# A change to a kernel

A Trainium2 kernel in Tile for eight cores. Each change is traced through the code before it is run; then its result is given, and at the end why.

## The inputs

From the reference program:

~~~python
kernel_name = 'mk_hybrid_d1_jaxref_r8_485be2'
~~~

The reference program's inputs, by name, type and shape, before any split over the cores:

~~~text
L0_attn_a_x: bfloat16 [16, 256, 128]
L0_attn_a_w_qkv: bfloat16 [128, 384]
L0_attn_a_w_out: bfloat16 [128, 128]
L0_attn_a_head_scales: bfloat16 [8]
L0_attn_b_Wq: bfloat16 [128, 128]
L0_attn_b_Wk: bfloat16 [128, 128]
L0_attn_b_Wv: bfloat16 [128, 128]
L0_ffn_Wr: bfloat16 [8, 128]
L0_ffn_br: bfloat16 [8]
L0_ffn_W1: bfloat16 [8, 512, 128]
L0_ffn_b1: bfloat16 [8, 512]
L0_ffn_W2: bfloat16 [8, 128, 512]
L0_ffn_b2: bfloat16 [8, 128]
L0_ffn_gamma: bfloat16 [128]
L0_ffn_beta: bfloat16 [128]
~~~

## The kernel

This version passes the check below.

~~~python
import concourse.bass as bass
from concourse import mybir
F32 = mybir.dt.float32
BF = mybir.dt.bfloat16
U32 = mybir.dt.uint32
ALU = mybir.AluOpType
ACT = mybir.ActivationFunctionType
AX = mybir.AxisListType
P = 128
LEAD = 12.0
PIN = False
def input_shard_spec():
    return {"L0_attn_a_x": (("core_a", "core_b", "hbm"), None, None)}
class Buf:
    def __init__(self, make=None, bank=False, ap=None):
        self.make, self.bank, self.ap = make, bank, ap
        self.slot = None
        self.writers, self.readers = [], []
        self.left = 0
    def __getitem__(self, k):
        return self.ap[k]
class Node:
    __slots__ = ("cost", "fn", "deps", "outs", "w", "r", "cp", "bias", "n", "end", "eng", "cols", "wait")
LAT = {"T": 0.17, "A": 0.22, "D": 0.13, "P": 0.18, "S": 1.0}
class Plan:
    def __init__(self, banks):
        self.nodes, self.banks, self.bias = [], banks, 0.0
        self.direct = None
    def op(self, cost, fn, r=(), w=(), acc=False):
        n = Node()
        n.cost, n.fn, n.w, n.r = cost, fn, w, r
        if self.direct is not None:
            self.direct(n)
            return
        n.deps, n.outs, n.bias, n.n = set(), [], self.bias, len(self.nodes)
        for t in r:
            n.deps.update(t.writers)
        for t in w:
            if acc and t.writers:
                n.deps.add(t.writers[0])
            else:
                n.deps.update(t.writers)
                n.deps.update(t.readers)
        for t in r:
            t.readers.append(n)
        for t in w:
            t.writers.append(n)
        for t in {id(t): t for t in (*r, *w)}.values():
            t.left += 1
        n.deps.discard(n)
        self.nodes.append(n)
    def order(self):
        for n in self.nodes:
            for d in n.deps:
                d.outs.append(n)
            n.wait = len(n.deps)
        for n in reversed(self.nodes):
            own = min(c / 1950.0 if e == "T" else c for e, c in n.cost.items())
            lat = max(LAT[e] for e in n.cost)
            n.cp = own + max([lat + o.cp for o in n.outs], default=0.0)
        free = {e: 0.0 for e in "TADPS"}
        ready = {e: [] for e in "TADPS"}
        avail = {}
        ticks = {}
        used = [None] * self.banks
        out = []
        def push(n):
            avail[n] = max([d.end + (LAT[d.eng] if d.eng != e0 else min(LAT[d.eng], 0.13 if d.eng != "T" else 0.0))
                            for d in n.deps for e0 in (next(iter(n.cost)),)], default=0.0)
            for e in n.cost:
                ready[e].append(n)
        for n in self.nodes:
            if n.wait == 0:
                push(n)
        now, left, running = 0.0, len(self.nodes), []
        while left:
            progress = False
            for e in "TADPS":
                if free[e] > now + 1e-9:
                    continue
                best = None
                for n in ready[e]:
                    if avail[n] > now + 1e-9:
                        continue
                    need = sum(1 for t in n.w if t.bank and t.slot is None)
                    if need > used.count(None):
                        continue
                    if best is None or n.cp + n.bias > best.cp + best.bias:
                        best = n
                if best is None:
                    continue
                n = best
                for x in n.cost:
                    ready[x].remove(n)
                for t in n.w:
                    if t.bank and t.slot is None:
                        t.slot = used.index(None)
                        used[t.slot] = t
                c = n.cost[e]
                if e == "T":
                    k = int(now / 3.41)
                    f = 1950.0 if ticks.get(k - 1, 0) >= 3060 else 1200.0
                    ticks[k] = ticks.get(k, 0) + c
                    c = c / f
                n.eng, n.end = e, now + c
                free[e] = n.end
                out.append((now, len(out), n))
                running.append(n)
                left -= 1
                progress = True
            if progress:
                continue
            nxt = min([free[e] for e in "TADPS" if free[e] > now + 1e-9] +
                      [avail[n] for e in "TADPS" for n in ready[e] if avail[n] > now + 1e-9] +
                      [n.end for n in running], default=None)
            now = max(now, nxt)
            for n in [n for n in running if n.end <= now + 1e-9]:
                running.remove(n)
                for o in n.outs:
                    o.wait -= 1
                    if o.wait == 0:
                        push(o)
                for t in {id(t): t for t in (*n.r, *n.w)}.values():
                    t.left -= 1
                    if t.left == 0 and t.bank and t.slot is not None:
                        used[t.slot] = None
        self.span = max(n.end for n in self.nodes)
        return out
def kernel(tc, ins, outs):
    nc = tc.nc
    out = outs[0]
    x_d = ins["L0_attn_a_x"]
    NB = 2
    nc.scalar.preload_act_table_set("natural_log_exp_and_others")
    with (
        tc.sbuf_pool(name="const", bufs=1) as cp,
        tc.sbuf_pool(name="work", bufs=1) as wp,
        tc.psum_pool(name="ps", bufs=1) as ps,
    ):
        plan = Plan(8)
        op = plan.op
        serial = [0]
        engines = {"T": nc.tensor, "A": nc.scalar, "D": nc.vector, "P": nc.gpsimd, "S": nc.sync}
        def sb(shape, dt, name):
            return Buf(ap=cp.tile(shape, dt, name=name))
        def rot(shape, dt, tag, bufs):
            return Buf(make=lambda: wp.tile(shape, dt, name=tag, tag=tag, bufs=bufs))
        def bank(shape, dt):
            t = Buf(bank=True)
            t.make = lambda: ps.tile(shape, dt, name="bank", tag=f"bank{t.slot}")
            return t
        def emit(n):
            for t in n.w:
                if t.ap is None:
                    t.ap = t.make()
            if PIN:
                seen = len(nc.cur_bb.bb.instructions)
            n.fn(n.eng)
            if PIN:
                pin(n.eng, seen)
        last = {}
        def pin(e, seen):
            for i in nc.cur_bb.bb.instructions[seen:]:
                if e != "S" and e in last and last[e].engine == i.engine:
                    tc.add_manual_dep(i, last[e].name,
                                      mybir.DependencyInfo(mybir.DependencyClass.NoSync, mybir.DependencyReason.DATA),
                                      reason="order")
                last[e] = i
        def pe(cols, fn, r, w, acc=False):
            op({"T": cols}, lambda e: fn(), r, w, acc)
        def dve(us, fn, r, w):
            op({"D": us}, lambda e: fn(nc.vector), r, w)
        def act(us, fn, r, w):
            op({"A": us}, lambda e: fn(nc.scalar), r, w)
        def pool(us, fn, r, w):
            op({"P": us}, lambda e: fn(nc.gpsimd), r, w)
        def dma(us, fn, r, w):
            op({"S": us}, lambda e: fn(nc.sync), r, w)
        def copy(dst, src, n, r, w, half=False):
            def go(e):
                if e == "A":
                    nc.scalar.copy(out=dst(), in_=src())
                else:
                    nc.vector.tensor_copy(out=dst(), in_=src())
            op({"A": n / 1200.0 + 0.052, "D": n / (1920.0 if half else 960.0) + 0.065}, go, r, w)
        x_bf = [sb([P, 2, P], BF, f"x_bf{b}") for b in range(NB)]
        for b in range(NB):
            nc.sync.dma_start(out=x_bf[b][:], in_=x_d[b].rearrange("(t p) d -> p t d", p=P))
        hs = sb([P, 8], BF, "hs")
        wqkv = sb([P, 384], BF, "wqkv")
        nc.scalar.dma_start(out=wqkv[:], in_=ins["L0_attn_a_w_qkv"][:, :])
        nc.scalar.dma_start(out=hs[:], in_=ins["L0_attn_a_head_scales"][:].partition_broadcast(P))
        ident = sb([P, P], BF, "ident")
        shift = sb([P, P], BF, "shift")
        nc.gpsimd.memset(ident[:], 0.0)
        nc.gpsimd.affine_select(out=ident[:], in_=ident[:], compare_op=ALU.not_equal, fill=1.0,
                                base=0, pattern=[[-1, P]], channel_multiplier=1)
        nc.gpsimd.affine_select(out=shift[:], in_=ident[:], compare_op=ALU.not_equal, fill=-1.0,
                                base=-127, pattern=[[0, P]], channel_multiplier=1)
        w1r = [sb([P, 4, 512], BF, f"w1r{h}") for h in range(2)]
        w1full = cp.tile([P, 8, 512], BF, name="w1T")
        w1T = [Buf(ap=w1full[:, e, :]) for e in range(8)]
        w2T = [sb([P, 4, 4, P], BF, f"w2T{h}") for h in range(2)]
        wr_n = sb([8, P], BF, "wr_n")
        br_n = sb([8, 1], BF, "br_n")
        b2_n = sb([8, P], BF, "b2_n")
        nc.gpsimd.dma_start(out=wr_n[:], in_=ins["L0_ffn_Wr"][:, :])
        nc.gpsimd.dma_start(out=br_n[:], in_=ins["L0_ffn_br"][:].unsqueeze(1))
        nc.gpsimd.dma_start(out=w1full[127:128, :, :], in_=ins["L0_ffn_b1"][:, :].unsqueeze(0))
        for h in range(2):
            e4 = slice(4 * h, 4 * h + 4)
            nc.sync.dma_start_transpose(out=w1r[h][:].rearrange("p e f -> p (e f)"),
                                        in_=ins["L0_ffn_W1"][e4].rearrange("e f d -> (e f) d"))
        wout = sb([P, P], BF, "wout")
        nc.scalar.dma_start(out=wout[:], in_=ins["L0_attn_a_w_out"][:, :])
        x_pr = sb([P, NB, 2, P], BF, "x_pr")
        nc.scalar.dma_start(out=x_pr[:], in_=x_d.rearrange("b (p t) d -> p b t d", t=2))
        wb_n = sb([P, 3, P], BF, "wb_n")
        for h in range(2):
            e4 = slice(4 * h, 4 * h + 4)
            nc.sync.dma_start_transpose(out=w2T[h][:].rearrange("p c e d -> p c (e d)"),
                                        in_=ins["L0_ffn_W2"][e4].rearrange("e d f -> (e d) f"))
        nc.gpsimd.dma_start(out=b2_n[:], in_=ins["L0_ffn_b2"][:, :])
        gam = sb([P, P], BF, "gam")
        bet = sb([P, P], BF, "bet")
        nc.sync.dma_start(out=bet[:], in_=ins["L0_ffn_beta"][:].partition_broadcast(P))
        for i, k in enumerate(("Wq", "Wk", "Wv")):
            nc.sync.dma_start(out=wb_n[:, i, :], in_=ins["L0_attn_b_" + k][:, :])
        nc.sync.dma_start(out=gam[:], in_=ins["L0_ffn_gamma"][:].partition_broadcast(P))
        for t, us in [(x_bf[0], 2.6), (x_bf[1], 0.7), (hs, 0.1), (wqkv, 0.4), (wr_n, 0.1), (br_n, 0.0), (wout, 0.2),
                      (x_pr, 0.4), (w1r[0], 1.8), (w1r[1], 1.8), (w2T[0], 1.8), (w2T[1], 1.8)] + \
                [(b2_n, 0.1), (bet, 0.2), (wb_n, 0.9), (gam, 0.3)]:
            op({"S": us}, lambda e: None, (), (t,))
        cmask = sb([P, P], BF, "cmask")
        eps = sb([P, 1], F32, "eps")
        dirs = sb([P, 8, 3], F32, "dirs")
        nc.vector.memset(eps[:], 1e-5)
        s3 = 1.0 / (3.0 ** 0.5)
        for j in range(3):
            dv = dirs[:].rearrange("p (a m z) j -> p a m z j", m=2, z=1 << (2 - j))
            for m in range(2):
                nc.vector.memset(dv[:, :, m, :, j], (2 * m - 1) * s3)
        nc.gpsimd.memset(cmask[:], 1.0)
        nc.gpsimd.affine_select(out=cmask[:], in_=cmask[:], compare_op=ALU.is_ge, fill=0.0,
                                base=0, pattern=[[1, P]], channel_multiplier=-1)
        va = [sb([P, 2, 8, 17], BF, f"va_{b}") for b in range(NB)]
        vb = [sb([P, 2, 16, 9], BF, f"vb_{b}") for b in range(NB)]
        ya = [[sb([P, 2, P], BF, f"ya_{b}_{l}") for l in range(2)] for b in range(NB)]
        wrep = [[sb([P, 2, 4, 32], BF, f"wrep_{b}_{l}") for l in range(2)] for b in range(NB)]
        wqa = sb([P, 2, 4, 2, 16], BF, "wqa")
        wqb = sb([P, 4, 4, 4, 8], BF, "wqb")
        nc.vector.memset(wqa[:], 0.0)
        for b in range(NB):
            nc.gpsimd.memset(va[b][:, :, :, 16:17], 1.0)
            nc.gpsimd.memset(ya[b][0][:, :, 127:128], 1.0)
        iota8 = sb([P, 2, 8], F32, "iota8")
        for e in range(8):
            nc.gpsimd.memset(iota8[:, :, e:e + 1], float(e))
        for b in range(NB):
            nc.gpsimd.memset(wrep[b][0][:], 0.0)
        nc.gpsimd.memset(wqb[:], 0.0)
        for b in range(NB):
            nc.gpsimd.memset(vb[b][:, :, :, 8:9], 1.0)
            nc.gpsimd.memset(ya[b][1][:, :, 127:128], 1.0)
            nc.gpsimd.memset(wrep[b][1][:], 0.0)
        op({"P": 3.0}, lambda e: None, (), (ident, cmask, shift))
        x1 = [sb([P, 2, P], F32, f"x1_{b}") for b in range(NB)]
        x2 = [sb([P, 2, P], F32, f"x2_{b}") for b in range(NB)]
        x3 = [sb([P, 2, P], F32, f"x3_{b}") for b in range(NB)]
        xo = [sb([P, 2, P], BF, f"xo_{b}") for b in range(NB)]
        ind = sb([P, 32], BF, "ind")
        wbT = sb([P, 3, P], BF, "wbT")
        wrT = sb([P, 2, 8], BF, "wrT")
        def prep_wqa():
            wq_v = wqkv[:, 0:128].rearrange("p (h d) -> p h d", d=16)
            pr = sb([P, 8, 3], F32, "pr")
            prs = sb([P, 8], F32, "prs")
            wq4 = wqkv[:, 0:128].rearrange("p (i v d) -> p i v d", v=2, d=16)
            pr4 = pr[:].rearrange("p (i v) d -> p i v d", v=2)
            dve(0.1, lambda v: v.tensor_tensor(out=pr[:], in0=wq_v[:, :, 0:3], in1=dirs[:], op=ALU.mult),
                (wqkv,), (pr,))
            dve(0.1, lambda v: v.tensor_reduce(out=prs[:], in_=pr[:], axis=AX.X, op=ALU.add), (pr,), (prs,))
            dve(0.1, lambda v: v.scalar_tensor_tensor(out=prs[:], in0=prs[:], scalar=4.0, in1=hs[:], op0=ALU.mult,
                                                      op1=ALU.mult), (prs, hs), (prs,))
            dve(0.1, lambda v: v.tensor_tensor(out=pr[:], in0=dirs[:], in1=prs[:].unsqueeze(2).to_broadcast([P, 8, 3]),
                                               op=ALU.mult), (prs,), (pr,))
            for v in range(2):
                pool(0.17, lambda g, v=v: g.tensor_copy(out=wqa[:, v, :, v, 3:16], in_=wq4[:, :, v, 3:16]),
                     (wqkv,), (wqa,))
            for v in range(2):
                dve(0.08, lambda d, v=v: d.tensor_tensor(out=wqa[:, v, :, v, 0:3], in0=wq4[:, :, v, 0:3],
                                                         in1=pr4[:, :, v, :], op=ALU.add), (wqkv, pr), (wqa,))
        def prep_router():
            wr_a = sb([8, P], F32, "wr_a")
            wr127 = sb([8, 1], F32, "wr127")
            wr_hl = sb([8, 2, P], BF, "wr_hl")
            pool(0.1, lambda v: v.tensor_copy(out=wr127[:], in_=wr_n[:, 127:128]), (wr_n,), (wr127,))
            pool(0.3, lambda v: v.tensor_scalar(out=wr_a[:], in0=wr_n[:], scalar1=wr127[:], scalar2=None,
                                                op0=ALU.subtract), (wr_n, wr127), (wr_a,))
            pool(0.1, lambda v: v.tensor_copy(out=wr_a[:, 127:128], in_=br_n[:]), (br_n,), (wr_a,))
            pool(0.2, lambda v: v.tensor_copy(out=wr_hl[:, 0, :], in_=wr_a[:]), (wr_a,), (wr_hl,))
            pool(0.3, lambda v: v.tensor_tensor(out=wr_hl[:, 1, :], in0=wr_a[:], in1=wr_hl[:, 0, :], op=ALU.subtract),
                 (wr_a, wr_hl), (wr_hl,))
            dve(0.2, lambda v: v.tensor_reduce(out=ind[:], in_=ident[:].rearrange("p (j e) -> p e j", j=4), axis=AX.X,
                                               op=ALU.max), (ident,), (ind,))
            pw = bank([P, 2, 8], BF)
            def go():
                for i in range(2):
                    nc.tensor.transpose(pw[:, i, :], wr_hl[:, i, :], ident[0:8, 0:8])
            pe(128, go, (wr_hl, ident), (pw,))
            dve(0.08, lambda v: v.tensor_copy(out=wrT[:], in_=pw[:]), (pw,), (wrT,))
        def prep_w1():
            for e in range(8):
                pb = bank([P, 512], F32)
                pe(512, lambda e=e, pb=pb: nc.tensor.matmul(pb[:], lhsT=shift[:], rhs=w1r[e // 4][:, e % 4, :],
                                                            start=True, stop=True), (w1r[e // 4], shift), (pb,))
                copy(lambda e=e: w1T[e][0:127, :], lambda pb=pb: pb[0:127, :], 512, (pb,), (w1T[e],))
        def prep_wb():
            pb = bank([P, 3, P], BF)
            def go():
                for i in range(3):
                    nc.tensor.transpose(pb[:, i, :], wb_n[:, i, :], ident[:])
            pe(384, go, (wb_n, ident), (pb,))
            copy(lambda: wbT[:], lambda: pb[:], 384, (pb,), (wbT,), half=True)
            pq = wbT[:, 0, :].rearrange("p (i v d) -> p i v d", v=4, d=8)
            for v in range(4):
                pool(0.15, lambda g, v=v: g.tensor_copy(out=wqb[:, v, :, v, :], in_=pq[:, :, v, :]), (wbT,), (wqb,))
        def ln_stats(b, src, name):
            st = sb([P, 2, 6], F32, f"st{name}")
            mv = sb([P, 2, 2], F32, f"mv{name}")
            rs = sb([P, 2], F32, f"rs{name}")
            def s(v):
                for t in range(2):
                    v.bn_stats(out=st[:, t, :], in_=src[:, t, :])
                for t in range(2):
                    v.bn_aggr(out=mv[:, t, :], in_=st[:, t, :])
            dve(0.6, s, (src,), (st, mv))
            act(0.19, lambda a: a.activation(out=rs[:], in_=mv[:, :, 1], func=ACT.Ln, bias=eps[:]), (mv,), (rs,))
            act(0.1, lambda a: a.activation(out=rs[:], in_=rs[:], func=ACT.Exp, scale=-0.5), (rs,), (rs,))
            return mv, rs
        def ln_apply(eng, us, dst, src, mv, rs, n=P):
            def go(v):
                for t in range(2):
                    v.tensor_scalar(out=dst[:, t, 0:n], in0=src[:, t, 0:n], scalar1=mv[:, t, 0:1],
                                    scalar2=rs[:, t:t + 1], op0=ALU.subtract, op1=ALU.mult)
            eng(us, go, (src, mv, rs), (dst,))
        def transposed(src, ap, name):
            pt = bank([P, 2, P], BF)
            def go():
                for t in range(2):
                    nc.tensor.transpose(pt[:, t, :], ap(t), ident[:])
            pe(256, go, (src, ident), (pt,))
            dst = sb([P, 2 * P], BF, name)
            copy(lambda: dst[:], lambda: pt[:].rearrange("p t q -> p (t q)"), 256, (pt,), (dst,), half=True)
            return dst
        def attn(b, name, src, wqT, wq, nv, wkvT, wk, wv, V, hd, scale, causal):
            nh = 4 * nv
            mv, rs = ln_stats(b, src, name)
            y = sb([P, 2, P], BF, f"y{name}")
            ln_apply(dve, 0.46, y, src, mv, rs)
            yT = transposed(y, lambda t: y[:, t, :], f"yT{name}")
            kT = sb([P, 256], BF, f"kT{name}")
            qT = [sb([P, 2, 256], BF, f"qT{name}{g}") for g in range(nv // 2)]
            pk = bank([P, 256], F32)
            pe(256, lambda: nc.tensor.matmul(pk[:], lhsT=wk(), rhs=yT[:], start=True, stop=True), (yT, wkvT), (pk,))
            copy(lambda: kT[:], lambda: pk[:], 256, (pk,), (kT,))
            for g in range(nv // 2):
                pq = bank([P, 2, 256], F32)
                def go(pq=pq, g=g):
                    for v in range(2):
                        nc.tensor.matmul(pq[:, v, :], lhsT=wq(2 * g + v), rhs=yT[:], start=True, stop=True)
                pe(512, go, (yT, wqT), (pq,))
                copy(lambda g=g: qT[g][:], lambda pq=pq: pq[:], 512, (pq,), (qT[g],))
                if g == 0:
                    pv = bank([P, 2, P], F32)
                    def gov():
                        for t in range(2):
                            nc.tensor.matmul(pv[:, t, :], lhsT=yT[:, t * P:(t + 1) * P], rhs=wv(), start=True, stop=True)
                    pe(256, gov, (yT, wkvT), (pv,))
                    copy(lambda: V[:, :, :, 0:hd], lambda: pv[:].rearrange("p t (h d) -> p t h d", d=hd), 256, (pv,), (V,))
            po = bank([P, 2, nh, hd + 1], F32)
            first = [True]
            for g in range(nv // 2):
                for r in range(2):
                    for c in range(2):
                        qs = P if (causal and c == 1) else 0
                        nq = 256 - qs
                        Ss = [bank([P, 2, nq], F32) for _ in range(2)]
                        def go(Ss=Ss, g=g, r=r, c=c, qs=qs):
                            for v in range(2):
                                for rr in range(2):
                                    i = 2 * r + rr
                                    nc.tensor.matmul(Ss[rr][:, v, :], lhsT=kT[32 * i:32 * i + 32, c * P:(c + 1) * P],
                                                     rhs=qT[g][32 * i:32 * i + 32, v, qs:256], start=True, stop=True)
                        pe(2 * nq + 150, go, (kT, qT[g]), Ss)
                        for rr in range(2):
                            pT = rot([P, 2, 256], BF, f"pT{b}", 8)
                            S = Ss[rr]
                            act(2 * nq / 1200.0 + 0.052,
                                lambda a, pT=pT, S=S, nq=nq: a.activation(out=pT[:, :, 0:nq], in_=S[:], func=ACT.Exp,
                                                                          scale=scale), (S,), (pT,))
                            if causal:
                                dve(0.2, lambda v, pT=pT: v.tensor_tensor(
                                    out=pT[:, :, 0:P], in0=pT[:, :, 0:P],
                                    in1=cmask[:].unsqueeze(1).to_broadcast([P, 2, P]), op=ALU.mult), (pT, cmask), (pT,))
                            def gop(pT=pT, rr=rr, g=g, r=r, c=c, qs=qs):
                                for v in range(2):
                                    h = nv * (2 * r + rr) + 2 * g + v
                                    for t in range(2):
                                        if causal and t < c:
                                            continue
                                        o0 = t * P - qs
                                        nc.tensor.matmul(po[:, t, h, :], lhsT=pT[:, v, o0:o0 + P], rhs=V[:, c, h, :],
                                                         start=first[0], stop=True, skip_group_check=True)
                                        first[0] = False
                            pe(260, gop, (pT, V), (po,), acc=True)
            rl = sb([P, 2, nh], F32, f"rl{name}")
            dve(0.16, lambda v: v.reciprocal(out=rl[:], in_=po[:, :, :, hd]), (po,), (rl,))
            return po, rl
        def attn_a(b):
            po, rl = attn(b, f"a{b}", x_bf[b], wqa, lambda v: wqa[:, v].rearrange("p i v d -> p (i v d)"), 2,
                          wqkv, lambda: wqkv[:, 128:256], lambda: wqkv[:, 256:384], va[b], 16, 0.25, True)
            on = sb([P, 2, 8, 16], BF, f"on{b}")
            dve(0.34, lambda v: v.tensor_tensor(out=on[:], in0=po[:, :, :, 0:16],
                                                in1=rl[:].unsqueeze(3).to_broadcast([P, 2, 8, 16]), op=ALU.mult),
                (po, rl), (on,))
            oT = transposed(on, lambda t: on[:, t].rearrange("p h d -> p (h d)"), f"oT{b}")
            pr_ = bank([P, 2, P], F32)
            oTv = oT[:].rearrange("c (q t) -> c t q", t=2)
            def go():
                for t in range(2):
                    nc.tensor.matmul(pr_[:, t, :], lhsT=oTv[:, t, :], rhs=wout[:], start=True, stop=True)
            pe(256, go, (oT, wout), (pr_,))
            dve(0.34, lambda v: v.tensor_tensor(out=x1[b][:], in0=pr_[:], in1=x_pr[:, b], op=ALU.add), (pr_, x_pr),
                (x1[b],))
        def attn_b(b):
            po, rl = attn(b, f"b{b}", x2[b], wqb, lambda v: wqb[:, v].rearrange("p i v d -> p (i v d)"), 4,
                          wbT, lambda: wbT[:, 1, :], lambda: wbT[:, 2, :], vb[b], 8, 1.0 / (8.0 ** 0.5), False)
            on = sb([P, 2, 16, 8], F32, f"onb{b}")
            dve(0.34, lambda v: v.tensor_tensor(out=on[:], in0=po[:, :, :, 0:8],
                                                in1=rl[:].unsqueeze(3).to_broadcast([P, 2, 16, 8]), op=ALU.mult),
                (po, rl), (on,))
            dve(0.3, lambda v: v.tensor_tensor(out=x3[b][:], in0=on[:].rearrange("p t h d -> p t (h d)"), in1=x2[b][:],
                                               op=ALU.add), (on, x2[b]), (x3[b],))
        def ffn(b, l, src, dst):
            nm = f"f{b}{l}"
            mv, rs = ln_stats(b, src, nm)
            yg = ya[b][l]
            ln_apply(dve, 0.46, yg, src, mv, rs, 127)
            yT = transposed(yg, lambda t: yg[:, t, :], f"yT{nm}")
            yf = sb([P, 2, P], F32, f"yf{nm}")
            ln_apply(pool, 1.53, yf, src, mv, rs)
            xb = sb([P, 2, P], F32, f"xb{nm}")
            def goxb(g):
                i = g.tensor_tensor(out=xb[:], in0=src[:], in1=bet[:].unsqueeze(1).to_broadcast([P, 2, P]), op=ALU.add)
                if b == 1 and l == 0:
                    tc.hold_ready_signals([list(range(8))], i.ins)
            pool(0.62, goxb, (src, bet), (xb,))
            pl = bank([P, 2, 8], F32)
            def gol():
                for t in range(2):
                    for i in range(2):
                        nc.tensor.matmul(pl[:, t, :], lhsT=yT[:, t * P:(t + 1) * P], rhs=wrT[:, i, :],
                                         start=(i == 0), stop=(i == 1))
            pe(256, gol, (yT, wrT), (pl,))
            lg = sb([P, 2, 8], F32, f"lg{nm}")
            mx = sb([P, 2, 8], F32, f"mx{nm}")
            ix = sb([P, 2, 8], U32, f"ix{nm}")
            dl = sb([P, 2], F32, f"dl{nm}")
            ex = sb([P, 2], F32, f"ex{nm}")
            ixf = sb([P, 2, 2], F32, f"ixf{nm}")
            w01 = sb([P, 2, 2, 8], F32, f"w01{nm}")
            pw = sb([P, 2, 2], F32, f"pw{nm}")
            dve(0.08, lambda v: v.tensor_copy(out=lg[:], in_=pl[:]), (pl,), (lg,))
            def gom(v):
                for t in range(2):
                    v.max(out=mx[:, t, :], in_=lg[:, t, :])
            dve(0.16, gom, (lg,), (mx,))
            dve(0.08, lambda v: v.tensor_tensor(out=dl[:], in0=mx[:, :, 1], in1=mx[:, :, 0], op=ALU.subtract), (mx,), (dl,))
            act(0.1, lambda a: a.activation(out=ex[:], in_=dl[:], func=ACT.Exp), (dl,), (ex,))
            def goi(v):
                for t in range(2):
                    v.max_index(out=ix[:, t, :], in_max=mx[:, t, :], in_values=lg[:, t, :])
            dve(0.16, goi, (mx, lg), (ix,))
            dve(0.08, lambda v: v.tensor_copy(out=ixf[:].rearrange("p i t -> p t i"), in_=ix[:, :, 0:2]), (ix,), (ixf,))
            dve(0.1, lambda v: v.tensor_tensor(out=w01[:], in0=iota8[:].unsqueeze(1).to_broadcast([P, 2, 2, 8]),
                                               in1=ixf[:].unsqueeze(3).to_broadcast([P, 2, 2, 8]), op=ALU.is_equal),
                (ixf,), (w01,))
            dl1 = sb([P, 2], F32, f"dl1{nm}")
            dve(0.08, lambda v: v.tensor_scalar(out=dl1[:], in0=ex[:], scalar1=1.0, scalar2=None, op0=ALU.add), (ex,), (dl1,))
            dve(0.08, lambda v: v.reciprocal(out=pw[:, 0, :], in_=dl1[:]), (dl1,), (pw,))
            dve(0.08, lambda v: v.tensor_tensor(out=pw[:, 1, :], in0=pw[:, 0, :], in1=ex[:], op=ALU.mult), (pw, ex), (pw,))
            dve(0.1, lambda v: v.tensor_tensor(out=w01[:], in0=w01[:], in1=pw[:].unsqueeze(3).to_broadcast([P, 2, 2, 8]),
                                               op=ALU.mult), (w01, pw), (w01,))
            w = wrep[b][l]
            dve(0.13, lambda v: v.tensor_tensor(out=w[:, :, :, 0:8], in0=w01[:, 0].unsqueeze(2).to_broadcast([P, 2, 4, 8]),
                                                in1=w01[:, 1].unsqueeze(2).to_broadcast([P, 2, 4, 8]), op=ALU.add),
                (w01,), (w,))
            wT = transposed(w, lambda t: w[:, t].rearrange("p j e -> p (j e)"), f"wT{nm}")
            yE = [sb([P, 2, 256], BF, f"yE{nm}{g}") for g in range(4)]
            for k in range(2):
                pws = [bank([P, 2, 256], F32) for _ in range(2)]
                def go(k=k, pws=pws):
                    for j in range(2):
                        for i in range(2):
                            g = 2 * k + i
                            nc.tensor.matmul(pws[i][:, j, :],
                                             lhsT=ind[32 * g:32 * g + 32, 2 * g + j:2 * g + j + 1].to_broadcast([32, P]),
                                             rhs=wT[32 * g:32 * g + 32, :], start=True, stop=True)
                pe(512 + 150, go, (wT, ind), pws)
                for i in range(2):
                    dve(0.6, lambda v, i=i, k=k, pws=pws: v.tensor_tensor(
                        out=yE[2 * k + i][:], in0=pws[i][:], in1=yT[:].unsqueeze(1).to_broadcast([P, 2, 256]), op=ALU.mult),
                        (pws[i], yT), (yE[2 * k + i],))
            po = bank([P, 2, P], F32)
            def gob():
                for t in range(2):
                    nc.tensor.matmul(po[:, t, :], lhsT=wT[0:8, t * P:(t + 1) * P], rhs=b2_n[:], start=(t == 0), stop=True,
                                     skip_group_check=True)
            pe(256 + 150, gob, (wT, b2_n), (po,))
            for e in range(8):
                for g in range(2):
                    ph = bank([P, 2, 256], F32)
                    def go1(ph=ph, e=e, g=g):
                        for c in range(2):
                            f0 = (2 * g + c) * P
                            nc.tensor.matmul(ph[:, c, :], lhsT=w1T[e][:, f0:f0 + P], rhs=yE[e // 2][:, e % 2, :],
                                             start=True, stop=True)
                    pe(512, go1, (yE[e // 2], w1T[e]), (ph,))
                    hT = rot([P, 2, 256], BF, f"hT{b}", 8)
                    def relu(en, hT=hT, ph=ph):
                        if en == "A":
                            nc.scalar.activation(out=hT[:], in_=ph[:], func=ACT.Relu)
                        else:
                            nc.vector.tensor_scalar(out=hT[:], in0=ph[:], scalar1=0.0, scalar2=None, op0=ALU.max)
                    op({"A": 0.48, "D": 0.6}, relu, (ph,), (hT,))
                    def go2(hT=hT, e=e, g=g):
                        for c in range(2):
                            for t in range(2):
                                nc.tensor.matmul(po[:, t, :], lhsT=hT[:, c, t * P:(t + 1) * P],
                                                 rhs=w2T[e // 4][:, 2 * g + c, e % 4, :],
                                                 start=False, stop=True, skip_group_check=True)
                    pe(512, go2, (hT, w2T[e // 4]), (po,), acc=True)
            z = sb([P, 2, P], F32, f"z{nm}")
            dve(0.34, lambda v: v.tensor_tensor(out=z[:], in0=po[:], in1=yf[:], op=ALU.add), (po, yf), (z,))
            mv2, rs2 = ln_stats(b, z, nm + "z")
            def gog(v):
                for t in range(2):
                    v.scalar_tensor_tensor(out=z[:, t, :], in0=z[:, t, :], scalar=mv2[:, t, 0:1], in1=gam[:],
                                           op0=ALU.subtract, op1=ALU.mult)
            dve(0.52, gog, (mv2, gam), (z,))
            def god(v):
                for t in range(2):
                    v.scalar_tensor_tensor(out=dst[:, t, :], in0=z[:, t, :], scalar=rs2[:, t:t + 1], in1=xb[:, t, :],
                                           op0=ALU.mult, op1=ALU.add)
            dve(0.52, god, (z, rs2, xb), (dst,))
        def gather(b):
            every = cp.tile([P, 8, 2 * P], BF, name=f"every{b}")
            with tc.collective(replica_groups=[list(range(8))], shared_outs=[every[:]], sems=1) as cc:
                (recv,) = cc.sems
                inc = cc.remote_dma_broadcast_einops(every[:], xo[b][:].rearrange("p t d -> p (t d)"),
                                                     remote_sem=recv, repeat="R p f -> S p R f")
                cc.wait_inc(recv, inc, acquire=[every[:]])
            nc.sync.dma_start(out=out.rearrange("(r b) (p t) d -> b p r (t d)", b=2, t=2)[b], in_=every[:])
        prep_wqa()
        prep_router()
        prep_w1()
        prep_wb()
        for b in range(NB):
            plan.bias = LEAD * (1 - b)
            attn_a(b)
            ffn(b, 0, x1[b], x2[b])
            attn_b(b)
            ffn(b, 1, x3[b], xo[b])
            op({"P": 3.0}, lambda e, b=b: gather(b), (xo[b],), ())
        for _, _, n in plan.order():
            emit(n)
        print("model span", plan.span)
~~~

## The check

Each version is built for the chip and then run in the instruction-level simulator with its race detector on. The run must end, and the outputs must be finite and agree with the reference within bounds. A version can fail by a data race, a semaphore race, a deadlock, NaN or inf, wrong values, a read of memory that it has not written, or a refusal by the build. The simulator fills memory that was never written with NaN and refuses most reads of bytes that still belong to an earlier tile. Tile gives a tile its slot at its first write; tiles of one tag take their slots in the order in which the code first writes them, while other ready work may be reordered; a deadlock over slots is found when the kernel is built.

## Change 1, to the kernel above

~~~diff
--- before.py
+++ after.py
@@ -142,7 +142,9 @@
         serial = [0]
         engines = {"T": nc.tensor, "A": nc.scalar, "D": nc.vector, "P": nc.gpsimd, "S": nc.sync}
         def sb(shape, dt, name):
-            return Buf(ap=cp.tile(shape, dt, name=name))
+            t = Buf(ap=cp.tile(shape, dt, name=name))
+            t.name = name
+            return t
         def rot(shape, dt, tag, bufs):
             return Buf(make=lambda: wp.tile(shape, dt, name=tag, tag=tag, bufs=bufs))
         def bank(shape, dt):
@@ -394,7 +396,7 @@
                                                      rhs=qT[g][32 * i:32 * i + 32, v, qs:256], start=True, stop=True)
                         pe(2 * nq + 150, go, (kT, qT[g]), Ss)
                         for rr in range(2):
-                            pT = rot([P, 2, 256], BF, f"pT{b}", 8)
+                            pT = rot([P, 2, 256], BF, f"pT{b}", 16)
                             S = Ss[rr]
                             act(2 * nq / 1200.0 + 0.052,
                                 lambda a, pT=pT, S=S, nq=nq: a.activation(out=pT[:, :, 0:nq], in_=S[:], func=ACT.Exp,
@@ -527,7 +529,7 @@
                             nc.tensor.matmul(ph[:, c, :], lhsT=w1T[e][:, f0:f0 + P], rhs=yE[e // 2][:, e % 2, :],
                                              start=True, stop=True)
                     pe(512, go1, (yE[e // 2], w1T[e]), (ph,))
-                    hT = rot([P, 2, 256], BF, f"hT{b}", 8)
+                    hT = rot([P, 2, 256], BF, f"hT{b}", 16)
                     def relu(en, hT=hT, ph=ph):
                         if en == "A":
                             nc.scalar.activation(out=hT[:], in_=ph[:], func=ACT.Relu)
~~~

### Trace

1. The diff, hunk by hunk.
 - Hunk 1, `sb`: the `Buf` is bound to `t`, gets `t.name = name`, and is returned. The tile call, shape, dtype and name stay.
 - Hunk 2, `attn`: tags `pT0` and `pT1` go from 8 to 16 slots of [128, 2, 256] bf16.
 - Hunk 3, `ffn`: tags `hT0` and `hT1` go from 8 to 16 slots of the same shape.
 No PSUM tag, semaphore, index or engine instruction is touched.

2. Hunk 1: can the assignment fail, or shadow something? `class Buf` has no `__slots__` (only `Node` has), so a new attribute is accepted. Its methods are `__init__` and `__getitem__`, and no printed line reads `.name` of a `Buf`; `last[e].name` in `pin` is an instruction's, under `PIN = False`. The inner `t` is local to `sb`. `sb` still returns a `Buf` with `ap` set, so `emit` does not call `make` on it.

3. Hunks 2 and 3: does the space hold? One slot is 2·256·2 = 1024 bytes per partition. Four tags at 8 slots were 32768 bytes; at 16 they are 65536.
 - Weights and inputs: `w1r`, `w1full`, `w2T` are 8192 each, 24576 together. The other constants (`x_bf`, `x_pr`, `wqkv`, `va`, `vb`, `ya`, `wrep`, `x1` to `x3`, `xo`, router pieces and so on) come to about 22976. Sum about 47552.
 - `attn`: an a-call holds about 3776 (`y`, `yT`, `kT`, one `qT` of 1024, `on`, `oT`, small ones), a b-call about 4864. Two of each: 17280.
 - `ffn`: `yE` 4096, `yf`, `xb`, `z` 1024 each, `yT` and `wT` 512 each, small ones about 736: 8928. Four calls: 35712.
 - `every0`, `every1`: 4096 each, 8192.
 Const is about 108736 bytes; with 65536 the sum is 174272, about 170 KiB. The Trainium skill's SBUF page gives about 208 KiB usable on trn2 after the descriptor scratch. Some 38 KiB remain.

4. `pT` slots, by trips. In `attn_a(0)`, nv = 2: one g, two r, two c, two rr give 8 tiles. `attn_b(0)`, nv = 4, gives 16. So `pT0` sees 24 tiles in all. Formerly tile 8 waited for tile 0's release; now tiles 0 to 15 have their own slots, and tile 16 follows tile 0, whose last reader is a `gop` of `attn_a(0)`. Tile 23 follows tile 7. Can this close a cycle? `Plan` never models rotating slots, so its order and bank choices are the same as before. Each old wait for one of 8 slots becomes a wait for one of 16. Edges are only weakened, so no slot cycle appears that the old set lacked.

5. `hT` slots: each `ffn` makes 8·2 = 16 tiles, two calls per b, so `hT0` sees 32. Tiles 0 to 15 fill the first call; tile 16, the first of layer 1, reuses tile 0, read by `go2` of layer 0. Layer 1 depends on `dst` of layer 0, which follows `po`, hence every `go2`. Tile 16's wait is met long before it is needed.

6. Does a fresh slot expose unwritten bytes? The question is sharpest for `pT` with causal c = 1: nq = 128, so the activation writes `pT[:, :, 0:128]`. The mask reads columns 0:128. `gop` skips t = 0 and uses o0 = 128 − 128 = 0, so it reads 0:128. For c = 0, nq = 256 and o0 is 0 or 128, all written. `hT` is written whole by either arm of `relu` before `go2`. No read leans on an older tile's bytes.

7. Could more tiles in flight disturb PSUM? `S` and `ph` sit under `bank{slot}` tags with one slot each, and their releases still gate reuse. `first[0]` is consumed when the first `gop` is emitted; `acc=True` makes the others depend on `writers[0]`, so the first traced one is emitted first and alone starts the bank. `gob` starts the `ffn` bank likewise. Tile still tracks the writes to `po`. Nothing in this changes with the slot count, and the gather's semaphore is untouched.

8. Weighing. The riskiest new access is the half-written `pT` tile in a slot never used before; `o0 = t * P - qs` with `if causal and t < c: continue` keeps reads inside the written half. Space has a wide margin and slot waits are weaker. The forecast is a pass.

Verdict before the run: it passes the check (chance of passing: 95 in 100).

### Result

The version passed the check.

## Why change 1 passed

A near version deadlocked:

~~~text
concourse.bass_interp.DeadlockException: Deadlock detected!
Tile hT0_746 (needed by I-747, InstActivation from kernel.py::533) is waiting for a slot of tag 'hT0' (without tag= or offset=, a tile's tag is its name) of pool 'work' (bufs=8); all of that tag's slots are held by hT0_702, hT0_708, hT0_713, hT0_721, hT0_726, hT0_734, hT0_736, hT0_744.
Tile bank_759 (needed by I-760, InstMatmult from kernel.py::527) is waiting for a slot of tag 'bank0' of pool 'ps' (bufs=1); all of that tag's slots are held by bank_738.
If the tiles on a line above must be live at the same time, raise bufs= for their tag or give some of them another tag.
[cut]
~~~

From that version to this one:

~~~diff
--- before.py
+++ after.py
@@ -9,5 +9,5 @@
 P = 128
 LEAD = 12.0
-PIN = True
+PIN = False
 def input_shard_spec():
     return {"L0_attn_a_x": (("core_a", "core_b", "hbm"), None, None)}
@@ -143,5 +143,7 @@
         engines = {"T": nc.tensor, "A": nc.scalar, "D": nc.vector, "P": nc.gpsimd, "S": nc.sync}
         def sb(shape, dt, name):
-            return Buf(ap=cp.tile(shape, dt, name=name))
+            t = Buf(ap=cp.tile(shape, dt, name=name))
+            t.name = name
+            return t
         def rot(shape, dt, tag, bufs):
             return Buf(make=lambda: wp.tile(shape, dt, name=tag, tag=tag, bufs=bufs))
@@ -395,5 +397,5 @@
                         pe(2 * nq + 150, go, (kT, qT[g]), Ss)
                         for rr in range(2):
-                            pT = rot([P, 2, 256], BF, f"pT{b}", 8)
+                            pT = rot([P, 2, 256], BF, f"pT{b}", 16)
                             S = Ss[rr]
                             act(2 * nq / 1200.0 + 0.052,
@@ -528,5 +530,5 @@
                                              start=True, stop=True)
                     pe(512, go1, (yE[e // 2], w1T[e]), (ph,))
-                    hT = rot([P, 2, 256], BF, f"hT{b}", 8)
+                    hT = rot([P, 2, 256], BF, f"hT{b}", 16)
                     def relu(en, hT=hT, ph=ph):
                         if en == "A":
~~~

The place most likely to break is the slot order that `Plan` does not model. `order()` counts only `t.bank` slots; `rot` tiles have none, so its emission order may put more `hT` tiles in flight than a tag has slots.

The near version shows this. Under `PIN = True`, `pin` adds a NoSync edge from each instruction on a non-S engine to the one before it on that engine, so the planned order became binding. The message has I-747, an activation, waiting for one of 8 `hT0` slots, all held, and I-760, a matmul, waiting for `bank0`, held by bank_738. The rest is cut. Likely the `go2` matmuls that free `hT0` slots were chained behind I-760 on TensorE, and the reader that frees bank_738 is I-747 itself or stands behind it on ScalarE.

`PIN = False` removes those edges, so ready `go2` work can pass a stalled `go1`. That line also stands in the earlier passing kernel, which had 8 slots, so it alone was enough there. This change's `hT` and `pT` at 16 only lengthen the reuse distance, and the space holds: 174272 bytes per partition against about 208 KiB. The deciding rules come from the code (`pin`, `order`), the message, and the stated rule that other ready work may be reordered. 16 slots under `PIN = True`: not run.

On a chip. No chip run of this version is shown, and a pass in the simulator leaves that open.

The trace in hindsight. The forecast was right. One step is false, though the verdict does not rest on it: step 8 calls the half-written `pT` tile in a never-used slot a new access. Half-written tiles come only from `attn_a`, whose 8 tiles per b already took 8 fresh slots before the change; the tiles that newly get fresh slots are the first 8 of `attn_b`, where nq is 256 and every column is written. Step 4 decided it: it saw that `Plan` never models rotating slots and that every wait for one of 8 slots becomes a wait for one of 16. Recounted: 24 `pT0` tiles, 32 `hT0` tiles, 1024 bytes a slot, 65536 bytes for four tags, 108736 for const, about 38 KiB left; all agree. Step 2 notes `PIN = False` only in passing; the near run, which differs from the first passing kernel in that line alone, shows that it decides between a deadlock and a pass at 8 slots. The pass settles that the space and the slot order hold for this build; it does not check the byte sum itself. Step 6's account of the half-written `pT` rests on printed lines, and the run agrees.

To carry over. When slot counts change under a planner that does not model them, check whether per-engine order edges, such as those of `pin`, are on: with them a full slot tag and a full PSUM bank can block each other, while a larger `bufs=` only loosens waits if space allows.
